# Separate issue order for the vector engine's products in the two lead-in steps, with a revised contraction order for step 1

A Trainium2 kernel in raw Bass, reviewed for correctness before it was run.

## The reference

~~~python
import numpy as np
import jax
import jax.numpy as jnp
def _softmax(x, axis=-1):
    return jax.nn.softmax(x, axis=axis)
def _gelu(x):
    return jax.nn.gelu(x, approximate=True)
def _silu(x):
    return jax.nn.silu(x)
def _sigmoid(x):
    return jax.nn.sigmoid(x)
def _layernorm(x, axis=-1, eps=1e-05):
    m = jnp.mean(x, axis=axis, keepdims=True)
    v = jnp.var(x, axis=axis, keepdims=True)
    return (x - m) / jnp.sqrt(v + eps)
def _scatter_add(tgt, idx, src, axis=0):
    return tgt.at[idx].add(src)
def _segment_sum(src, seg, n):
    return jax.ops.segment_sum(src, seg, n)
kernel_name = 'mk_rec_standalone_d1_rec_r8_55eb64'
def setup_inputs(seed: int=0):
    np.random.seed(seed)
    _w = jnp.asarray
    def _rec_inputs():
        import jax
        import jax.numpy as jnp
        _rk = jax.random.key(seed)
        r_x = -0.000849101 + 1.0004 * jax.random.normal(jax.random.fold_in(_rk, 1), (512, 39, 16), jnp.float32)
        return r_x
    r_x = _rec_inputs()
    def _L0_rec_setup():
        import jax, jax.numpy as jnp
        import numpy as np
        LAYER_SIZES = [128, 128, 128]
        F0 = 39
        D = 16
        B = 256
        key = jax.random.key(seed)
        ks = jax.random.split(key, 4)
        field_nums = [F0, LAYER_SIZES[0] // 2, LAYER_SIZES[1] // 2]
        x = jax.random.normal(ks[0], (B, F0, D), dtype=jnp.float32)
        W0 = jax.random.normal(ks[1], (F0 * field_nums[0], LAYER_SIZES[0]), dtype=jnp.float32) * 0.05
        W1 = jax.random.normal(ks[2], (F0 * field_nums[1], LAYER_SIZES[1]), dtype=jnp.float32) * 0.05
        W2 = jax.random.normal(ks[3], (F0 * field_nums[2], LAYER_SIZES[2]), dtype=jnp.float32) * 0.05
        b0 = jnp.zeros((LAYER_SIZES[0],), jnp.float32)
        b1 = jnp.zeros((LAYER_SIZES[1],), jnp.float32)
        b2 = jnp.zeros((LAYER_SIZES[2],), jnp.float32)
        return {'x': x, 'W0': W0, 'W1': W1, 'W2': W2, 'b0': b0, 'b1': b1, 'b2': b2}
    _L0_rec_all = _L0_rec_setup()
    _L0_rec_in = {k: v for k, v in _L0_rec_all.items() if k in ('W0', 'W1', 'W2', 'b0', 'b1', 'b2')}
    del _L0_rec_all
    return {'r_x': r_x, 'L0_rec_W0': _L0_rec_in['W0'], 'L0_rec_W1': _L0_rec_in['W1'], 'L0_rec_W2': _L0_rec_in['W2'], 'L0_rec_b0': _L0_rec_in['b0'], 'L0_rec_b1': _L0_rec_in['b1'], 'L0_rec_b2': _L0_rec_in['b2']}
def reference(r_x, L0_rec_W0, L0_rec_W1, L0_rec_W2, L0_rec_b0, L0_rec_b1, L0_rec_b2):
    import jax
    import jax.numpy as jnp
    def _L0_rec_ref(x, W0, W1, W2, b0, b1, b2):
        import jax, jax.numpy as jnp
        import numpy as np
        LAYER_SIZES = [128, 128, 128]
        F0 = 39
        D = 16
        B = 256
        Ws = [W0, W1, W2]
        bs = [b0, b1, b2]
        h = x
        outs = []
        n_layers = len(LAYER_SIZES)
        for i, S in enumerate(LAYER_SIZES):
            Fk = h.shape[1]
            Wr = Ws[i].reshape(F0, Fk, S)
            out = jax.nn.relu(jnp.einsum('bfd,bgd,fgs->bsd', x, h, Wr) + bs[i][None, :, None])
            if i != n_layers - 1:
                h, direct = (out[:, :S // 2], out[:, S // 2:])
            else:
                direct = out
            outs.append(direct)
        result = jnp.concatenate(outs, axis=1)
        return jnp.sum(result, axis=-1)
    y = _L0_rec_ref(r_x, L0_rec_W0, L0_rec_W1, L0_rec_W2, L0_rec_b0, L0_rec_b1, L0_rec_b2)
    return y
_drawn_inputs = setup_inputs
def setup_inputs(seed=0):
    import zlib
    import numpy as np
    out = dict(_drawn_inputs(seed))
    spreads = {'L0_rec_b0': (0.0, 0.308), 'L0_rec_b1': (0.0, 0.481), 'L0_rec_b2': (0.0, 0.486)}
    factors = {}
    for name, (base, spread) in spreads.items():
        noise = np.random.default_rng([zlib.crc32(name.encode()), seed]).standard_normal(out[name].shape)
        drawn = base * np.exp(spread * noise) if base else spread * noise
        out[name] = jnp.asarray(drawn.astype(out[name].dtype))
    for name, factor in factors.items():
        out[name] = (out[name] * factor).astype(out[name].dtype)
    return out
~~~

## The kernel before

This version passed the check below.

~~~python
from contextlib import ExitStack
import concourse.bass as bass
from concourse import mybir
F32 = mybir.dt.float32
F32R = mybir.dt.float32r
ALU = mybir.AluOpType
ACT = mybir.ActivationFunctionType
AX_X = mybir.AxisListType.X
FIELDS = 39
DIM = 16
BATCH = 512
SIZE = 128
HALF = SIZE // 2
COLS = BATCH * DIM
N = 512
BLOCKS = COLS // N
PAIRS = BLOCKS // 2
LOOP = 4
assert LOOP % 2 == 0 and (BLOCKS - 4) % LOOP == 0
BB = N // DIM
T0 = -(-FIELDS * (FIELDS - 1) // 2 // 128) + 1
LOW_WEIGHTS = 64
SQUARE_FIELD = [*range(FIELDS), *range(LOW_WEIGHTS - FIELDS), *range(FIELDS), *range(LOW_WEIGHTS - FIELDS, FIELDS)]
T12 = -(-FIELDS // 2)
G = 2
TILES = (T0, T12, T12)
KINDS = ("VPWS", "PWPWPPVPPV", "PPWPVPPWPV")
G12 = len(KINDS[1])
SCHEDULE = "111112100122221001212222"
ORDER_0 = "00W 01W 02W 03W 11W 13W 10W 12W 16W 14W 15P 17W 18P 19V"
ORDER_1 = ("00W 01W 22W 27W 20W 21W 02W 10P 11W 12V 23P 03S 13W 14P 24V 15P 16V 25P 17P 18P 19V "
           "26P 28P 29V")
SPLIT2_AT_1 = 0
UNDER1_AT, UNDER2_AT = (0, 11), (1, 5)
WHOLE_RING, RAW_RING, HI_RING, LO_RING = 4, 4, 6, 4
V_LAG = 2
WARM = 12
XREP_AT = 5
SQUARE_AT = 9
SQUARE_LOW_AT = 12
RELU0_AT = 21
RELU1_AT = 0
RELU2_AT = 3
SUM1_AT = 7
SUM2_AT = 8
assert KINDS[1][-1] == KINDS[2][-1] == "V"
def steps(schedule):
    seen, full = [0, 0, 0], []
    for c in schedule:
        layer = int(c)
        full.append((layer, seen[layer], KINDS[layer][seen[layer]]))
        seen[layer] += 1
    assert seen == [len(k) for k in KINDS]
    return full
STEP = steps(SCHEDULE)
BEGIN = {-1: [(0, g, "W") for g in range(len(KINDS[0]))],
         0: [(int(e[0]), int(e[1]), e[2]) for e in ORDER_0.split()],
         1: [(int(e[0]), int(e[1]), e[2]) for e in ORDER_1.split()]}
def order(j):
    if isinstance(j, int):
        return [e for e in BEGIN.get(j, STEP) if 0 <= j + (1, 0, -1)[e[0]] < BLOCKS]
    return STEP
def before(kinds, j, pos):
    here = sum(e[2] in kinds for e in order(j)[:pos])
    if isinstance(j, int):
        return here + sum(e[2] in kinds for i in range(-1, j) for e in order(i))
    return before(kinds, 3, 0) + (j - 3) * sum(e[2] in kinds for e in STEP) + here
def first_of(j, layer):
    return next(g for l, g, _ in order(j) if l == layer)
def tiles_of(layer, g):
    return range(G * g, min(G * g + G, TILES[layer]))
def rows_of(layer, t):
    if layer == 0:
        return 128 if t < T0 - 1 else len(SQUARE_FIELD)
    return 128
def row_fields():
    fields = [f for f in range(FIELDS) for _ in range(3)]
    return fields + list(range(128 - len(fields)))
def pair_places():
    fields = row_fields()
    room = [[(p, t) for t in range(T0 - 1) for p in range(128) if fields[p] == f] for f in range(FIELDS)]
    held = [[] for _ in range(FIELDS)]
    def put(pair, tried):
        for f in pair:
            if f not in tried:
                tried.add(f)
                if len(held[f]) < len(room[f]):
                    held[f].append(pair)
                    return True
                for other in list(held[f]):
                    if put(other, tried):
                        held[f].remove(other)
                        held[f].append(pair)
                        return True
        return False
    for a in range(FIELDS):
        for b in range(a + 1, FIELDS):
            assert put((a, b), set())
    return [(p, t, f, pair[0] + pair[1] - f) for f in range(FIELDS) for (p, t), pair in zip(room[f], held[f])]
def weight_places():
    place, n = {}, {"split": 0, "whole": 0}
    for layer, g, kind in sorted(STEP):
        for t in tiles_of(layer, g):
            if kind != "W":
                place[layer, t] = n["split"]
                n["split"] += 1
            elif layer:
                place[layer, t] = n["whole"]
                n["whole"] += 1
            else:
                place[layer, t] = t
    return place, n["split"], n["whole"]
PLACE, N_SPLIT, N_WHOLE = weight_places()
SPLIT_TILES = [[t for l, g, k in sorted(STEP) if l == layer and k != "W" for t in tiles_of(l, g)]
               for layer in range(3)]
SPLIT_FROM = [PLACE[layer, ts[0]] for layer, ts in enumerate(SPLIT_TILES)]
SPLIT_COUNT = [len(ts) for ts in SPLIT_TILES]
SPLIT0 = [(PLACE[0, tiles_of(0, g)[0]], tiles_of(0, g)) for g, k in enumerate(KINDS[0]) if k != "W"]
WHOLE_FROM = [None] + [min(PLACE[layer, t] for g, k in enumerate(KINDS[layer]) if k == "W" for t in tiles_of(layer, g))
                       for layer in (1, 2)]
FOLD = (range(0, G), range(G, 2 * G), range(2 * G, T0))
assert sorted(e[:2] for e in BEGIN[1]) == sorted(e[:2] for e in STEP)
assert sorted(e[:2] for e in BEGIN[0]) == sorted(e[:2] for e in STEP if e[0] < 2)
assert len(SPLIT0) > 0 and SPLIT_COUNT[1] <= 16 and SPLIT_COUNT[2] <= 16
def cin(nc, x, x0, w0a, w0b, w0c, w1, w2, w1_whole, w2_whole, b, out):
    with ExitStack() as ctx:
        def sb(name, shape, dt=F32):
            return ctx.enter_context(nc.sbuf_tensor(name, shape, dt))
        def psum(name, shape):
            return ctx.enter_context(nc.psum_tensor(name, shape, F32))
        def sem(name):
            return ctx.enter_context(nc.semaphore(name))
        w0_tail = sb("w0_tail", [128, T0 - 2 * G, SIZE])
        w_whole = sb("w_whole", [128, N_WHOLE, SIZE])
        w_hi = sb("w_hi", [128, N_SPLIT, SIZE], F32R)
        w_lo = sb("w_lo", [128, N_SPLIT, SIZE], F32R)
        bias = sb("bias", [128, 3])
        xfirst = sb("xfirst", [128, 1 + T0, N])
        xshift = xfirst[:, 1:1 + T0, :]
        xwide = sb("xwide", [128, 2, T12, N])
        z_whole = sb("z_whole", [128, WHOLE_RING, G, N])
        z_raw = sb("z_raw", [128, RAW_RING, G, N])
        z_hi = sb("z_hi", [128, HI_RING, G, N], F32R)
        z_lo = sb("z_lo", [128, LO_RING, G, N], F32R)
        squares = sb("squares", [128, N], F32R)
        direct = sb("direct", [128, 2, N])
        last = sb("last", [128, N])
        sums01 = sb("sums01", [128, BATCH])
        sums2 = sb("sums2", [128, BATCH])
        acc = [psum(f"acc{l}", [128, N]) for l in range(3)]
        h = [psum("h0", [128, N]), psum("h1", [128, N])]
        xrep_psum = psum("xrep_psum", [128, N])
        z_psum = psum("z_psum", [128, G, N])
        stage = [None, xwide[:, 1, T12 - 4:T12, :].rearrange("p a (b s) -> p (a b) s", s=SIZE),
                 xwide[:, 1, T12 - 8:T12 - 4, :].rearrange("p a (b s) -> p (a b) s", s=SIZE)]
        xsecond = xwide[:, 1, 0:1 + T0, :]
        w0_head = sums2[:].rearrange("p (t s) -> p t s", s=SIZE)
        zeros = z_hi[:, HI_RING - 1, 0, :]
        w0_parts = z_raw[:].rearrange("p a g n -> p (a g n)")
        w0_part = [w0_parts[:, 2 * ts[0] * SIZE:2 * (ts[-1] + 1) * SIZE].rearrange("p (e t s) -> p e t s", e=2, s=SIZE)
                   for ts in FOLD]
        w0_in = [sem(f"w0_in{k}") for k in range(len(FOLD))]
        w0_folded = sem("w0_folded")
        w_staged = [None, sem("w1_staged"), sem("w2_staged")]
        w_whole_in = [None, sem("w1_whole_in"), sem("w2_whole_in")]
        w_hi_made = sem("w_hi_made")
        w_lo_made = sem("w_lo_made")
        w0_third_made = sem("w0_third_made")
        w1_lo_made = sem("w1_lo_made")
        w2_lo_made = sem("w2_lo_made")
        bias_in = sem("bias_in")
        xfirst_in = sem("xfirst_in")
        xlast_in = sem("xlast_in")
        xfirst_head_in = [sem("xfirst_head_in0"), sem("xfirst_head_in1")]
        xsecond_in = [sem(f"xsecond_in{g}") for g in range(3)]
        xw_in = [[sem(f"xw_in{p}_{g}") for g in range(G12)] for p in range(2)]
        made = {k: sem(f"z_made_{k}") for k in "WPV"}
        hi_made = sem("hi_made")
        lo_made = {"P": sem("lo_made_P"), "V": sem("lo_made_V")}
        square_x_in = sem("square_x_in")
        square_made = sem("square_made")
        square_lo_made = sem("square_lo_made")
        square_used = sem("square_used")
        whole_used = sem("whole_used")
        split_used = sem("split_used")
        xrep_ready = sem("xrep_ready")
        h_ready = [sem("h0_ready"), sem("h1_ready")]
        acc_read = [sem(f"acc_read{l}") for l in range(3)]
        summed = sem("summed")
        zero_set = sem("zero_set")
        zeros_made = sem("zeros_made")
        out_sent = sem("out_sent")
        def step_of(pair, par):
            return 2 * pair + 1 + par
        def slot(kinds, pair, par, pos, ring):
            j = step_of(pair, par)
            return before(kinds, j if isinstance(j, int) else 3 + par, pos) % ring
        for kinds, ring in (("W", WHOLE_RING), ("P", RAW_RING), ("PV", HI_RING), ("PV", LO_RING)):
            assert LOOP * sum(e[2] in kinds for e in STEP) % ring == 0
        def w0_of(ts):
            first, tensor = (0, w0_head) if ts[-1] < 2 * G else (2 * G, w0_tail)
            return tensor[:, ts[0] - first:ts[-1] + 1 - first, :]
        def has_squares(j):
            return not isinstance(j, int) or (0, len(KINDS[0]) - 1, "S") in order(j)
        def place_of(j, layer):
            return [e[:2] for e in order(j)].index((layer, len(KINDS[layer]) - 1))
        def made_all(j, layer):
            at = max(i for i, e in enumerate(order(j)) if e[0] == layer and e[2] != "S")
            kind = order(j)[at][2]
            return made[kind], before(kind, j, at) + 1
        def ready(eng, semaphore, value):
            if not isinstance(value, int) or value > 0:
                eng.wait_ge(semaphore, value)
        def take(eng, z, hi, lo, layer, g):
            n = len(tiles_of(layer, g))
            return eng.tensor_tensor(lo[:, 0:n, :], z[:, 0:n, :], hi[:, 0:n, :].bitcast(F32), ALU.subtract)
        block = ctx.enter_context(nc.Block())
        @block.sync
        def _(sp):
            def load_first(j, landed, slots=range(1 + T0), tile=xfirst):
                src = bass.AP(x0.tensor, x0.offset + 128 * (1 + T0) * N * j + N * slots[0],
                              [[(1 + T0) * N, 128], [1, len(slots) * N]])
                sp.dma_start(tile[:, slots[0]:slots[-1] + 1, :], src).then_inc(landed, 16)
            def load_wide(j, half, g):
                src = bass.AP(x.tensor, x.offset + 128 * T12 * N * j + 128 * G * N * g, [[G * N, 128], [1, G * N]])
                sp.dma_start(xwide[:, half, G * g:G * (g + 1), :], src).then_inc(xw_in[half][g], 16)
            def refill(pair, par):
                j = step_of(pair, par)
                for pos, (layer, g, kind) in enumerate(order(j)):
                    if layer == 0 and g == len(KINDS[0]) - 1 and not (isinstance(j, int) and j + 2 >= BLOCKS):
                        sp.wait_ge(*made_all(j, 0))
                        load_first(j + 2, xfirst_in, range(0, T0))
                        if kind == "S":
                            sp.wait_ge(square_lo_made, before("S", j, pos) + 1)
                        load_first(j + 2, square_x_in, range(T0, 1 + T0))
                    if layer == 2 and not (isinstance(j, int) and j + 1 >= BLOCKS):
                        sp.wait_ge(made[kind], before(kind, j, pos) + 1)
                        load_wide(j + 1, par, g)
            load_first(0, xfirst_head_in[0], range(0, 1 + G))
            sp.dma_start(w0_part[0], w0a).then_inc(w0_in[0], 16)
            sp.dma_start(w0_part[1], w0b).then_inc(w0_in[1], 16)
            load_first(0, xfirst_head_in[1], range(1 + G, 1 + 2 * G))
            sp.dma_start(w0_part[2], w0c).then_inc(w0_in[2], 16)
            sp.dma_start(bias[:], b).then_inc(bias_in, 16)
            load_first(0, xfirst_in, range(1 + 2 * G, T0))
            load_first(0, xlast_in, range(T0, 1 + T0))
            load_first(1, xsecond_in[0], range(0, 1 + G), xsecond)
            load_first(1, xsecond_in[1], range(1 + G, 1 + 2 * G), xsecond)
            load_first(1, xsecond_in[2], range(1 + 2 * G, 1 + T0), xsecond)
            wide = [g for layer, g, _ in order(0) if layer == 1]
            load_wide(0, 0, wide[0])
            sp.dma_start(w_whole[:, 0:WHOLE_FROM[2], :], w1_whole).then_inc(w_whole_in[1], 16)
            load_wide(0, 0, wide[1])
            sp.dma_start(stage[1][:, 0:SPLIT_COUNT[1], :], w1).then_inc(w_staged[1], 16)
            for g in wide[2:]:
                load_wide(0, 0, g)
            sp.wait_ge(*made_all(-1, 0))
            load_first(2, xfirst_head_in[0], range(0, 1 + G))
            sp.dma_start(stage[2][:, 0:SPLIT_COUNT[2], :], w2).then_inc(w_staged[2], 16)
            load_first(2, xfirst_head_in[1], range(1 + G, 1 + 2 * G))
            load_first(2, xfirst_in, range(1 + 2 * G, T0))
            load_first(2, square_x_in, range(T0, 1 + T0))
            sp.dma_start(w_whole[:, WHOLE_FROM[2]:N_WHOLE, :], w2_whole).then_inc(w_whole_in[2], 16)
            sp.wait_ge(*made_all(0, 0))
            for g in range(G12 - 4):
                load_wide(1, 1, g)
            sp.wait_ge(w1_lo_made, 2)
            sp.wait_ge(whole_used, before("W", 1, 0))
            for g in range(G12 - 2, G12):
                load_wide(1, 1, g)
            sp.wait_ge(w2_lo_made, 2)
            sp.wait_ge(whole_used, before("W", 1, 6))
            for g in range(G12 - 4, G12 - 2):
                load_wide(1, 1, g)
            for par in range(2):
                refill(0, par)
            with sp.Fori(1, PAIRS - 2) as pair:
                for par in range(2):
                    refill(pair, par)
            for par in range(2):
                refill(PAIRS - 2, par)
            done = BATCH - BB
            sp.wait_ge(summed, 2 * BLOCKS - 1)
            sp.dma_start(out[0:HALF, :], sums01[HALF:SIZE, :]).then_inc(out_sent, 16)
            sp.dma_start(out[HALF:SIZE, :], sums01[0:HALF, :]).then_inc(out_sent, 16)
            sp.dma_start(out[SIZE:2 * SIZE, 0:done], sums2[:, 0:done]).then_inc(out_sent, 16)
            sp.wait_ge(summed, 2 * BLOCKS + 1)
            sp.dma_start(out[SIZE:2 * SIZE, done:BATCH], sums2[:, done:BATCH]).then_inc(out_sent, 16)
            sp.wait_ge(out_sent, 64)
        @block.vector
        def _(dve):
            def products(pair, par, pos):
                j = step_of(pair, par)
                layer, g, kind = order(j)[pos]
                if kind == "S":
                    return
                n = len(tiles_of(layer, g))
                rows = rows_of(layer, G * g)
                if layer == 0:
                    if isinstance(j, int) and j == -1:
                        if g < len(xfirst_head_in):
                            dve.wait_ge(xfirst_head_in[g], 16)
                        elif g == len(xfirst_head_in):
                            dve.wait_ge(xfirst_in, 16)
                        else:
                            dve.wait_ge(xlast_in, 16)
                    elif isinstance(j, int) and j == 0:
                        if g < len(xsecond_in):
                            dve.wait_ge(xsecond_in[g], 16)
                    elif isinstance(j, int) and j == 1:
                        if g == 0:
                            dve.wait_ge(xrep_ready, 1)
                        if g < len(xfirst_head_in):
                            dve.wait_ge(xfirst_head_in[g], 32)
                        elif g == len(xfirst_head_in):
                            dve.wait_ge(xfirst_in, 32)
                    elif g == 0:
                        dve.wait_ge(xrep_ready, j)
                        dve.wait_ge(xfirst_in, 16 * (j + 1))
                    if isinstance(j, int) and j < 1:
                        tile = xfirst if j < 0 else xsecond
                        in0 = tile[0:rows, 0:1, :].to_broadcast([rows, n, N])
                        in1 = tile[0:rows, 1 + G * g:1 + G * g + n, :]
                    else:
                        in0 = xrep_psum[0:rows, None, :].to_broadcast([rows, n, N])
                        in1 = xshift[0:rows, G * g:G * g + n, :]
                    if g == len(KINDS[0]) - 1:
                        in0 = in1
                elif layer == 1:
                    if g == first_of(j, 1):
                        dve.wait_ge(h_ready[0], 2 * (j + 1))
                    dve.wait_ge(xw_in[1 - par % 2][g], 16 * (pair + par // 2 + par % 2 + 1))
                    in0 = h[0][:, None, :].to_broadcast([128, n, N])
                    in1 = xwide[:, 1 - par % 2, G * g:G * g + n, :]
                else:
                    if g == first_of(j, 2):
                        dve.wait_ge(h_ready[1], 2 * j)
                    in0 = h[1][:, None, :].to_broadcast([128, n, N])
                    in1 = xwide[:, par % 2, G * g:G * g + n, :]
                number = before(kind, j, pos)
                if kind == "W":
                    ready(dve, whole_used, number - WHOLE_RING + 1)
                    dst = z_whole[0:rows, slot("W", pair, par, pos, WHOLE_RING), 0:n, :]
                elif kind == "P":
                    ready(dve, lo_made["P"], number - RAW_RING + 1)
                    dst = z_raw[0:rows, slot("P", pair, par, pos, RAW_RING), 0:n, :]
                else:
                    ready(dve, lo_made["V"], number)
                    dst = z_psum[0:rows, 0:n, :]
                nc.vector.tensor_tensor(dst, in0, in1, ALU.mult).then_inc(made[kind], 1)
            def subtract(pair, par, pos):
                j = step_of(pair, par)
                layer, g, _ = order(j)[pos]
                number = before("PV", j, pos)
                dve.wait_ge(hi_made, number + 1)
                ready(dve, split_used, number - LO_RING + 1)
                take(nc.vector, z_psum,
                     z_hi[:, slot("PV", pair, par, pos, HI_RING)],
                     z_lo[:, slot("PV", pair, par, pos, LO_RING)], layer, g).then_inc(lo_made["V"], 1)
            def sum_direct(j, half):
                dve.wait_ge(acc_read[1], j + 1)
                nc.vector.tensor_reduce(sums01[:, bass.ds(BB * j, BB)],
                                        direct[:, half, :].rearrange("p (b d) -> p b d", d=DIM),
                                        AX_X, ALU.add).then_inc(summed, 1)
            def sum_last(j):
                dve.wait_ge(acc_read[2], j + 1)
                nc.vector.tensor_reduce(sums2[:, bass.ds(BB * j, BB)],
                                        last[:].rearrange("p (b d) -> p b d", d=DIM),
                                        AX_X, ALU.add).then_inc(summed, 1)
            def sum_last_half(k):
                dve.wait_ge(acc_read[2], BLOCKS + k)
                first = BB * (BLOCKS - 1) + BB // 2 * k
                nc.vector.tensor_reduce(sums2[:, first:first + BB // 2],
                                        last[:, N // 2 * k:N // 2 * (k + 1)].rearrange("p (b d) -> p b d", d=DIM),
                                        AX_X, ALU.add).then_inc(summed, 1)
            def step(pair, par):
                j = step_of(pair, par)
                late = []
                if (not isinstance(j, int) or j > 1) and order(j - 1)[-1][2] == "V":
                    late.append((V_LAG - 1, *((pair, par - 1) if par else (pair - LOOP // 2, LOOP - 1)), len(order(j - 1)) - 1))
                for pos, (layer, g, kind) in enumerate(order(j)):
                    while late and (kind == "V" or pos > late[0][0]):
                        subtract(*late.pop(0)[1:])
                    if isinstance(j, int) and (j, pos) == UNDER1_AT:
                        split_under(1, w1_lo_made, len(SPLIT0) + 1)
                    if isinstance(j, int) and (j, pos) == UNDER2_AT:
                        split_under(2, w2_lo_made, len(SPLIT0) + 2)
                    if pos == SUM1_AT and not (isinstance(j, int) and j < 1):
                        sum_direct(j - 1, par % 2)
                    if pos == SUM2_AT and not (isinstance(j, int) and j < 2):
                        sum_last(j - 2)
                    products(pair, par, pos)
                    if kind == "V":
                        late.append((pos + V_LAG, pair, par, pos))
                kept = order(j)[-1][2] == "V" and not (isinstance(j, int) and j == 0)
                for p in late[:-1] if kept else late:
                    subtract(*p[1:])
            def split_under(layer, made_low, hi_count):
                under, n = slice(HALF, 128), SPLIT_COUNT[layer] - 1
                dve.wait_ge(w_hi_made, hi_count)
                nc.vector.tensor_tensor(w_hi[under, SPLIT_FROM[layer] + n, :], stage[layer][under, n, :],
                                        w_hi[under, SPLIT_FROM[layer] + n, :].bitcast(F32),
                                        ALU.subtract).then_inc(made_low, 1)
            def fold(k):
                ts = FOLD[k]
                dve.wait_ge(w0_in[k], 16)
                nc.vector.tensor_tensor(w0_of(ts), w0_part[k][:, 0], w0_part[k][:, 1], ALU.add).then_inc(w0_folded, 1)
            zero = z_whole[:, WHOLE_RING - 1, 0, :]
            nc.vector.memset(zero, 0.0).then_inc(zero_set, 1)
            dve.wait_ge(zero_set, 1)
            nc.vector.tensor_copy(zeros, zero).then_inc(zeros_made, 1)
            dve.wait_ge(zeros_made, 1)
            products(-1, 0, 0)
            fold(0)
            fold(1)
            products(-1, 0, 1)
            fold(2)
            for pos in range(2, len(order(-1))):
                products(-1, 0, pos)
            a, third = SPLIT0[-1][0], slice(LOW_WEIGHTS, LOW_WEIGHTS + FIELDS)
            dve.wait_ge(w_hi_made, len(SPLIT0))
            nc.vector.tensor_tensor(w_hi[third, a, :], w0_of([T0 - 1])[third, 0, :], w_hi[third, a, :].bitcast(F32),
                                    ALU.subtract).then_inc(w0_third_made, 1)
            step(-1, 1)
            for par in range(2):
                step(0, par)
            with dve.Fori(0, (BLOCKS - 4) // LOOP) as turn:
                for par in range(LOOP):
                    step(LOOP // 2 * turn + 1, par)
            for par in range(2):
                step(PAIRS - 1, par)
            subtract(PAIRS - 1, 1, len(order(BLOCKS)) - 1)
            for k in range(2):
                sum_last_half(k)
        @block.gpsimd
        def _(pool):
            def subtract(pair, par, pos):
                j = step_of(pair, par)
                layer, g, _ = order(j)[pos]
                number = before("PV", j, pos)
                if has_squares(j) and not any(e[2] == "P" for e in order(j)[SQUARE_LOW_AT:pos]) and pos >= SQUARE_LOW_AT:
                    pool.wait_ge(square_lo_made, before("S", j, place_of(j, 0)) + 1)
                pool.wait_ge(hi_made, number + 1)
                ready(pool, split_used, number - LO_RING + 1)
                take(nc.gpsimd, z_raw[:, slot("P", pair, par, pos, RAW_RING)],
                     z_hi[:, slot("PV", pair, par, pos, HI_RING)],
                     z_lo[:, slot("PV", pair, par, pos, LO_RING)], layer, g).then_inc(lo_made["P"], 1)
            def square_low(j):
                n = before("S", j, place_of(j, 0))
                pool.wait_ge(lo_made["P"], before("P", j, SQUARE_LOW_AT))
                pool.wait_ge(square_made, 2 * n + 2)
                nc.gpsimd.tensor_tensor(squares[0:FIELDS, :], xshift[0:FIELDS, T0 - 1, :],
                                        squares[0:FIELDS, :].bitcast(F32), ALU.subtract).then_inc(square_lo_made, 1)
            def step(pair, par):
                j = step_of(pair, par)
                for pos, (layer, g, kind) in enumerate(order(j)):
                    if isinstance(j, int) and j == 1 and pos == SPLIT2_AT_1:
                        split_layer(2, len(SPLIT0) + 2).then_inc(w2_lo_made, 1)
                    if pos == SQUARE_LOW_AT and has_squares(j):
                        square_low(j)
                    if kind == "P":
                        subtract(pair, par, pos)
            def split(raw, a, n, rows, hi_count):
                pool.wait_ge(w_hi_made, hi_count)
                return nc.gpsimd.tensor_tensor(w_lo[0:rows, a:a + n, :], raw, w_hi[0:rows, a:a + n, :].bitcast(F32),
                                               ALU.subtract)
            def split_layer(layer, hi_count):
                n = SPLIT_COUNT[layer] - 1
                return split(stage[layer][:, 0:n, :], SPLIT_FROM[layer], n, 128, hi_count)
            for i, (a, ts) in enumerate(SPLIT0[:-1]):
                split(w0_of(ts), a, len(ts), 128, i + 1).then_inc(w_lo_made, 1)
            split_layer(1, len(SPLIT0) + 1).then_inc(w1_lo_made, 1)
            step(-1, 1)
            for par in range(2):
                step(0, par)
            with pool.Fori(0, (BLOCKS - 4) // LOOP) as turn:
                for par in range(LOOP):
                    step(LOOP // 2 * turn + 1, par)
            for par in range(2):
                step(PAIRS - 1, par)
        @block.tensor
        def _(pe):
            def contract(pair, par, pos):
                j = step_of(pair, par)
                layer, g, kind = order(j)[pos]
                ts = tiles_of(layer, g)
                last_g = g == len(KINDS[layer]) - 1
                first_g = g == first_of(j, layer)
                bank = layer
                if isinstance(j, int) and (layer, j) in ((0, 0), (2, BLOCKS)):
                    bank = 2 - layer
                dst = acc[bank][:, :]
                number = before(kind, j, pos)
                def matmul(w, z, t, first, final):
                    rows = rows_of(layer, t)
                    if w is None:
                        weights = w0_of([t])[0:rows, 0, :]
                    else:
                        weights = w[0:rows, PLACE[layer, t] - (SPLIT_FROM[layer] if w is stage[layer] else 0), :]
                    return nc.tensor.matmul(dst, weights, z[0:rows, t - G * g, :],
                                            start=first and first_g and t == G * g,
                                            stop=final and t == TILES[layer] - 1)
                stacked = ts[-1] if layer and last_g else None
                if first_g:
                    if isinstance(j, int) and (layer, j) == (2, 1):
                        pe.wait_ge(acc_read[0], 2)
                    if isinstance(j, int) and layer == 0 and j < 2:
                        ready(pe, acc_read[0], j)
                    elif isinstance(j, int) and (layer, j) == (2, BLOCKS):
                        pe.wait_ge(acc_read[0], BLOCKS)
                    else:
                        ready(pe, acc_read[layer], j + (1, 0, -1)[layer])
                if kind == "W":
                    pe.wait_ge(made["W"], number + 1)
                    z = z_whole[:, slot("W", pair, par, pos, WHOLE_RING)]
                    w = None if layer == 0 else w_whole
                    if layer and isinstance(j, int) and j == layer - 1 and g == first_of(j, layer):
                        pe.wait_ge(w_whole_in[layer], 16)
                    if layer and KINDS[layer][g] != "W":
                        pe.wait_ge(w_staged[layer], 16)
                        w = stage[layer]
                    for t in ts:
                        mm = matmul(w, z, t, True, True)
                    mm.then_inc(whole_used, 1)
                    return
                if isinstance(j, int) and layer == 0 and j in (1, 2):
                    pe.wait_ge(w_lo_made, len(SPLIT0) - 1)
                    pe.wait_ge(w0_third_made, 1)
                if isinstance(j, int) and (layer, j) == (1, 0):
                    pe.wait_ge(w1_lo_made, 2)
                if isinstance(j, int) and (layer, j) == (2, 1):
                    pe.wait_ge(w2_lo_made, 2)
                if kind == "S":
                    pe.wait_ge(square_lo_made, number + 1)
                    matmul(w_hi, squares[:, None, :], ts[0], True, True).then_inc(square_used, 1)
                    return
                pe.wait_ge(hi_made, before("PV", j, pos) + 1)
                hi = z_hi[:, slot("PV", pair, par, pos, HI_RING)]
                for t in ts:
                    matmul(w_hi, hi, t, True, False)
                for t in ts:
                    if t != stacked:
                        matmul(w_lo, hi, t, False, False)
                pe.wait_ge(lo_made[kind], number + 1)
                lo = z_lo[:, slot("PV", pair, par, pos, LO_RING)]
                for t in ts:
                    mm = matmul(w_hi, lo, t, False, True)
                mm.then_inc(split_used, 1)
            def step(pair, par):
                for pos in range(len(order(step_of(pair, par)))):
                    contract(pair, par, pos)
            pe.wait_ge(zeros_made, 1)
            for _ in range(WARM):
                nc.tensor.matmul(acc[2][:, :], zeros[:, 0:SIZE], zeros, start=True, stop=True)
            for pos in range(len(order(-1))):
                if pos < len(FOLD):
                    pe.wait_ge(w0_folded, pos + 1)
                contract(-1, 0, pos)
            step(-1, 1)
            for par in range(2):
                step(0, par)
            with pe.Fori(0, (BLOCKS - 4) // LOOP) as turn:
                for par in range(LOOP):
                    step(LOOP // 2 * turn + 1, par)
            for par in range(2):
                step(PAIRS - 1, par)
        @block.scalar
        def _(act):
            def high_part(pair, par, pos):
                j = step_of(pair, par)
                layer, g, kind = order(j)[pos]
                n = len(tiles_of(layer, g))
                rows = rows_of(layer, G * g)
                act.wait_ge(made[kind], before(kind, j, pos) + 1)
                ready(act, split_used, before("PV", j, pos) - HI_RING + 1)
                if kind == "P":
                    src = z_raw[0:rows, slot("P", pair, par, pos, RAW_RING), 0:n, :]
                else:
                    src = z_psum[0:rows, 0:n, :]
                nc.scalar.copy(z_hi[0:rows, slot("PV", pair, par, pos, HI_RING), 0:n, :], src).then_inc(hi_made, 1)
            def relu(dst, src, layer, rows):
                return nc.scalar.activation(dst, src, ACT.Relu, bias=bias[rows, layer:layer + 1])
            def wait_acc(layer, j):
                at = place_of(j, layer)
                if order(j)[at][2] == "W":
                    act.wait_ge(whole_used, before("W", j, at) + 1)
                elif order(j)[at][2] == "S":
                    act.wait_ge(square_used, before("S", j, at) + 1)
                else:
                    act.wait_ge(split_used, before("PV", j, at) + 1)
            def copy_xrep(j):
                if isinstance(j, int) and j == 1:
                    act.wait_ge(xfirst_head_in[0], 32)
                else:
                    act.wait_ge(xfirst_in, 16 * (j + 1))
                if not isinstance(j, int) or j > 1:
                    act.wait_ge(*made_all(j - 1, 0))
                nc.scalar.copy(xrep_psum[:], xfirst[:, 0, :]).then_inc(xrep_ready, 1)
            def square(j):
                n, rows = before("S", j, place_of(j, 0)), len(SQUARE_FIELD)
                act.wait_ge(square_x_in, 16 * (n + 1))
                ready(act, square_used, n)
                nc.scalar.activation(squares[0:rows, :], xshift[0:rows, T0 - 1, :], ACT.Square).then_inc(square_made, 1)
            def square_whole(j):
                act.wait_ge(square_made, 2 * before("S", j, place_of(j, 0)) + 1)
                nc.scalar.activation(xshift[0:FIELDS, T0 - 1, :], xshift[0:FIELDS, T0 - 1, :],
                                     ACT.Square).then_inc(square_made, 1)
            def relu0(j, half):
                wait_acc(0, j)
                if not isinstance(j, int) or j >= 0:
                    act.wait_ge(*made_all(j, 1))
                a = acc[2 if isinstance(j, int) and j == 0 else 0]
                relu(h[0][0:HALF, :], a[0:HALF, :], 0, slice(0, HALF)).then_inc(h_ready[0], 1)
                relu(h[0][HALF:, :], a[0:HALF, :], 0, slice(0, HALF)).then_inc(h_ready[0], 1)
                relu(direct[HALF:, half, :], a[HALF:, :], 0, slice(HALF, SIZE)).then_inc(acc_read[0], 1)
            def relu1(j, half):
                wait_acc(1, j - 1)
                if not isinstance(j, int) or j > 1:
                    act.wait_ge(*made_all(j - 1, 2))
                a = acc[1]
                relu(h[1][0:HALF, :], a[HALF:, :], 1, slice(HALF, SIZE)).then_inc(h_ready[1], 1)
                relu(h[1][HALF:, :], a[HALF:, :], 1, slice(HALF, SIZE)).then_inc(h_ready[1], 1)
                relu(direct[0:HALF, half, :], a[0:HALF, :], 1, slice(0, HALF)).then_inc(acc_read[1], 1)
            def relu2(j):
                wait_acc(2, j - 1)
                relu(last[:], acc[2][:, :], 2, slice(0, SIZE)).then_inc(acc_read[2], 1)
            def relu2_half(k):
                cols = slice(N // 2 * k, N // 2 * (k + 1))
                wait_acc(2, BLOCKS)
                relu(last[:, cols], acc[0][:, cols], 2, slice(0, SIZE)).then_inc(acc_read[2], 1)
            def step(pair, par):
                j = step_of(pair, par)
                def has(low, high):
                    return not isinstance(j, int) or low <= j <= high
                for pos, (layer, g, kind) in enumerate(order(j)):
                    if pos == XREP_AT and has(2, BLOCKS - 2):
                        copy_xrep(j)
                    if pos == SQUARE_AT and has(1, BLOCKS - 2):
                        square(j)
                    if pos == SQUARE_AT + 1 and has(1, BLOCKS - 2):
                        square_whole(j)
                    if pos == RELU0_AT and has(1, BLOCKS - 2):
                        relu0(j, par % 2)
                    if isinstance(j, int) and j == 1 and pos == SPLIT2_AT_1:
                        split_layer(2)
                    if pos == RELU1_AT and has(1, BLOCKS):
                        relu1(j, par % 2)
                    if pos == RELU2_AT and has(2, BLOCKS):
                        relu2(j)
                    if kind in "PV":
                        high_part(pair, par, pos)
                if isinstance(j, int) and j == 0:
                    copy_xrep(1)
                    relu0(j, par % 2)
            def split(raw, a, n, rows):
                nc.scalar.copy(w_hi[0:rows, a:a + n, :], raw).then_inc(w_hi_made, 1)
            def split_layer(layer):
                act.wait_ge(w_staged[layer], 16)
                split(stage[layer][:, 0:SPLIT_COUNT[layer], :], SPLIT_FROM[layer], SPLIT_COUNT[layer], 128)
            act.wait_ge(w0_folded, len(FOLD))
            for a, ts in SPLIT0:
                split(w0_of(ts), a, len(ts), 128)
            act.wait_ge(bias_in, 16)
            relu0(-1, 0)
            split_layer(1)
            step(-1, 1)
            for par in range(2):
                step(0, par)
            with act.Fori(0, (BLOCKS - 4) // LOOP) as turn:
                for par in range(LOOP):
                    step(LOOP // 2 * turn + 1, par)
            for par in range(2):
                step(PAIRS - 1, par)
            for k in range(2):
                relu2_half(k)
def kernel(r_x, L0_rec_W0, L0_rec_W1, L0_rec_W2, L0_rec_b0, L0_rec_b1, L0_rec_b2):
    import numpy as np
    import concourse.bacc as bacc
    from concourse.bass_utils import run_bass_kernel_spmd
    x = np.asarray(r_x).transpose(1, 0, 2).reshape(FIELDS, BLOCKS, N).transpose(1, 0, 2)
    w0 = np.asarray(L0_rec_W0).reshape(FIELDS, FIELDS, SIZE)
    w0a = np.zeros((128, T0, SIZE), np.float32)
    w0b = np.zeros((128, T0, SIZE), np.float32)
    x0 = np.zeros((BLOCKS, 128, 1 + T0, N), np.float32)
    x0[:, :, 0] = x[:, row_fields()]
    for p, t, own, other in pair_places():
        x0[:, p, 1 + t] = x[:, other]
        w0a[p, t] = w0[own, other]
        w0b[p, t] = w0[other, own]
    for p, f in enumerate(SQUARE_FIELD):
        x0[0 if p < FIELDS else 2:, p, T0] = x[0 if p < FIELDS else 2:, f]
        w0a[p, T0 - 1] = w0[f, f]
    pairs = [(t, T12 + t if t < T12 - 1 else t) for t in range(T12)]
    def tiled(w):
        w = w.reshape(FIELDS, HALF, SIZE)
        return w[pairs].reshape(T12, 128, SIZE).transpose(1, 0, 2)
    def some(w, layer, whole):
        return w[:, [t for g, k in enumerate(KINDS[layer]) if (k == "W") == whole for t in tiles_of(layer, g)]]
    def swapped(w):
        return np.concatenate([w[..., HALF:], w[..., :HALF]], axis=-1)
    w1 = tiled(swapped(np.asarray(L0_rec_W1)))
    w2 = tiled(np.asarray(L0_rec_W2))
    arrays = {
        "x": np.repeat(x[:, pairs].reshape(BLOCKS, G12, G, 2, N).transpose(0, 1, 3, 2, 4), HALF, axis=2),
        "x0": x0,
        **{name: np.stack([w0a[:, ts[0]:ts[-1] + 1], w0b[:, ts[0]:ts[-1] + 1]], axis=1)
           for name, ts in zip(("w0a", "w0b", "w0c"), FOLD)},
        "w1": some(w1, 1, False),
        "w2": some(w2, 2, False),
        "w1_whole": some(w1, 1, True),
        "w2_whole": some(w2, 2, True),
        "b": np.stack([np.asarray(L0_rec_b0), swapped(np.asarray(L0_rec_b1)), np.asarray(L0_rec_b2)], axis=1),
    }
    arrays = {k: np.ascontiguousarray(v) for k, v in arrays.items()}
    nc = bacc.Bacc("TRN2", target_bir_lowering=False, num_devices=1,
                   dynamic_dma_scratch_size=1024)
    args = [nc.dram_tensor(k, v.shape, F32, kind="ExternalInput").ap() for k, v in arrays.items()]
    out = nc.dram_tensor("out", (2 * SIZE, BATCH), F32, kind="ExternalOutput").ap()
    cin(nc, *args, out)
    r = run_bass_kernel_spmd(nc, [arrays], core_ids=[0])
    return np.ascontiguousarray(r.results[0]["out"].T)
~~~

## The change

The vector engine gets its own product order for steps 0 and 1 (`PRODUCTS_0`, `PRODUCTS_1`), while the other engines keep `ORDER_0` and `ORDER_1`. Products of kind P, which need no free slot of the `z_whole` ring, are moved ahead of W products that would stall on it. Group 21 becomes a split product, 02W moves ahead of layer 2 in step 1, and the first wide loads follow the new product order. Within each kind the sequence is unchanged, so ring slots and semaphore counts still come from `before`.

~~~diff
--- before.py
+++ after.py
@@ -27,10 +27,13 @@
 KINDS = ("VPWS", "PWPWPPVPPV", "PPWPVPPWPV")
 G12 = len(KINDS[1])
 SCHEDULE = "111112100122221001212222"
 ORDER_0 = "00W 01W 02W 03W 11W 13W 10W 12W 16W 14W 15P 17W 18P 19V"
-ORDER_1 = ("00W 01W 22W 27W 20W 21W 02W 10P 11W 12V 23P 03S 13W 14P 24V 15P 16V 25P 17P 18P 19V "
+ORDER_1 = ("00W 01W 02W 22W 27W 20W 21P 10P 11W 12V 23P 03S 13W 14P 24V 15P 16V 25P 17P 18P 19V "
            "26P 28P 29V")
+PRODUCTS_0 = "00W 01W 02W 03W 11W 13W 10W 12W 15P 16W 14W 18P 17W 19V"
+PRODUCTS_1 = ("00W 01W 02W 21P 22W 27W 20W 10P 11W 12V 23P 03S 13W 14P 24V 15P 16V 25P 17P 18P 19V "
+              "26P 28P 29V")
 SPLIT2_AT_1 = 0
 UNDER1_AT, UNDER2_AT = (0, 11), (1, 5)
 WHOLE_RING, RAW_RING, HI_RING, LO_RING = 4, 4, 6, 4
 V_LAG = 2
@@ -55,8 +58,13 @@
 STEP = steps(SCHEDULE)
 BEGIN = {-1: [(0, g, "W") for g in range(len(KINDS[0]))],
          0: [(int(e[0]), int(e[1]), e[2]) for e in ORDER_0.split()],
          1: [(int(e[0]), int(e[1]), e[2]) for e in ORDER_1.split()]}
+def turns(j):
+    if j == 0 or j == 1:
+        names = (ORDER_0, ORDER_1)[j].split()
+        return [names.index(e) for e in (PRODUCTS_0, PRODUCTS_1)[j].split()]
+    return range(len(order(j)))
 def order(j):
     if isinstance(j, int):
         return [e for e in BEGIN.get(j, STEP) if 0 <= j + (1, 0, -1)[e[0]] < BLOCKS]
     return STEP
@@ -246,9 +254,9 @@
             load_first(0, xlast_in, range(T0, 1 + T0))
             load_first(1, xsecond_in[0], range(0, 1 + G), xsecond)
             load_first(1, xsecond_in[1], range(1 + G, 1 + 2 * G), xsecond)
             load_first(1, xsecond_in[2], range(1 + 2 * G, 1 + T0), xsecond)
-            wide = [g for layer, g, _ in order(0) if layer == 1]
+            wide = [order(0)[pos][1] for pos in turns(0) if order(0)[pos][0] == 1]
             load_wide(0, 0, wide[0])
             sp.dma_start(w_whole[:, 0:WHOLE_FROM[2], :], w1_whole).then_inc(w_whole_in[1], 16)
             load_wide(0, 0, wide[1])
             sp.dma_start(stage[1][:, 0:SPLIT_COUNT[1], :], w1).then_inc(w_staged[1], 16)
@@ -377,9 +385,10 @@
                 j = step_of(pair, par)
                 late = []
                 if (not isinstance(j, int) or j > 1) and order(j - 1)[-1][2] == "V":
                     late.append((V_LAG - 1, *((pair, par - 1) if par else (pair - LOOP // 2, LOOP - 1)), len(order(j - 1)) - 1))
-                for pos, (layer, g, kind) in enumerate(order(j)):
+                for pos in turns(j) if isinstance(j, int) else range(len(order(j))):
+                    kind = order(j)[pos][2]
                     while late and (kind == "V" or pos > late[0][0]):
                         subtract(*late.pop(0)[1:])
                     if isinstance(j, int) and (j, pos) == UNDER1_AT:
                         split_under(1, w1_lo_made, len(SPLIT0) + 1)
~~~

## The check

The check is the build for the chip, then a run in the instruction-level simulator with its race detector on. The run must end, and the outputs must be finite and agree with the reference within bounds. The ways it can end:

A. it passes
B. a data race: two accesses to the same memory (SBUF, PSUM or DRAM) that nothing orders, a PSUM bank conflict among them
C. a semaphore race: a wait that different increments can meet, or an increment or clear that is not ordered with a wait and can change what the wait sees
D. deadlock or hang: instructions wait on each other for ever, whether the build finds the cycle, the simulator stops, or the run times out
E. NaN or inf turns up in an output or on the way
F. wrong values: finite, but they differ from the reference by more than the check allows
G. a read of memory that was never written or still holds another tile's data, or an access out of bounds
H. the build refuses the kernel: no space, an operand or instruction that the hardware rules do not allow, or a check of the builder such as low-precision accumulation
I. the chip stops the program with an error

## The review, before the run

**Counts per kind.** Correctness needs W, P and V products each to be made in the order their consumers expect.
- Step 0 W is 00 01 02 03 11 13 10 12 16 14 17 in both lists. P is 15, 18 and V is 19.
- Step 1 W is 00 01 02 22 27 20 11 13 in both lists. P starts 21, 10, 23, 14 in both, and V agrees.
- `products` still receives the position in `order(j)`, so `number`, `slot` and `made[kind]` agree with PE, ACT and Pool. Safe.

**Rings.** Changing 21 from W to P shifts later W and PV counts by one. Every engine derives them through `before`, and the loop assertions depend only on `STEP`. Safe.

**Weights for 21P.** PE waits `w2_lo_made` for 2 before any split group of layer 2 in step 1. Pool's `split_layer(2)` and DVE's `split_under` at position 5 supply the two. Neither depends on PE reaching 21P. Safe.

**Staging memory.** SP waits `whole_used` for `before("W", 1, 6)` = 15 + 6 = 21. That includes 20W, now the only group reading `stage[2]`. Safe.

**xfirst and xrep.** 02W waits `xfirst_in` for 32. `made_all(1, 0)` resolves to 02W, the last layer 0 product in both lists. Safe.

**Deadlock.**
- 15P and 18P in step 0 are P numbers 0 and 1 and need no ring wait.
- 17W has number 14 and needs `whole_used` 11, which PE reaches at 10W.
- `split_under(1)` needs `w_hi_made` 4, and ACT reaches that without these products.
- 16V in step 1 needs a load gated on 20W, which PE does earlier. No cycle found.

**`late` list.** Positions run backwards only before the first V of a step, so the lag logic is unaffected.

**h[1] in step 1: the place that deserves the least trust.** DVE's only wait for layer 2's input is `if g == first_of(j, 2): dve.wait_ge(h_ready[1], 2 * j)`. `first_of` walks `order(j)`. In the new `ORDER_1` the first layer 2 entry is 22W, so `first_of(1, 2)` is 2.

`PRODUCTS_1` runs 00W 01W 02W 21P 22W. DVE therefore reaches 21P first with g = 1, skips the wait, and reads `in0 = h[1][:, None, :]`. The `h_ready[1]` wait comes one product later, at 22W.

Other waits do not close this hole:
- 21P has P number 2, so the `lo_made["P"]` wait is for 2 - 4 + 1 = -1 and is omitted.
- 00W waits `xrep_ready` 1, which ACT posts in `copy_xrep(1)`, before `relu0(0)`, `split_layer(2)` and `relu1(1)`.
- 02W has W number 17 and waits `whole_used` 14, meaning PE finished 14W of step 0. `relu1(1)` needs 19V of step 0, through `split_used`.
- The `xfirst` loads are issued by SP and do not depend on `relu1`.
- DVE waits on `acc_read[1]` only in `sum_direct`, at position 7, after 21P.

The reverse direction is open too. `relu1` waits for `made_all(j - 1, 2)` only when j > 1, so at j = 1 ACT writes h1 without regard to DVE's read. No happens-before path joins ACT's two writes of h1 and DVE's read in either direction, and both touch the same PSUM bank.

**Which symptom comes first.** `relu1(1)` is the first writer of h1.
- If PE's backlog delays `relu1`, 21P reads NaN fill and that could be reported first.
- If 01W and 02W are held by their x loads, queued behind the `w2` load, the read lands during or after the write. Values may then be right while the accesses remain unordered.

The estimated times are close. The race detector should object in either interleaving, unless a check on NaN or unwritten memory stops the run earlier.

**Numerics.** The hi/lo split for group 21 is the one used in steady state. Shapes and dtypes are unchanged.

Chances: A 3, B 70, C 1, D 3, E 11, F 2, G 8, H 1, I 1.

Forecast: B

## The result

The version failed with a data race.

~~~text
PsumBankConflict: PSUM bank conflict (core 0): DVE READ(h1) and the earlier Activation WRITE(h1) both use PSUM bank 4, partitions 0-31, and nothing orders them: the earlier instruction is Activation instruction #16 and engine DVE is only synchronized with Activation instructions through #11. Two engines may not access one 2048-byte PSUM bank within the same 32-partition quadrant at the same time, reads included and whether or not their bytes overlap (here partitions 0-63 on Activation and 0-127 on DVE): the bank is one single-ported RAM per partition and the hardware does not arbitrate. On trn2 the NEFF runs to completion and NRT reports TRAINIUM_NC_ERROR_TYPE_PSUM_COLLISION (NRT_EXEC_COMPLETED_WITH_ERR, code 1004), a colliding read can return corrupted data and a colliding Activation or DVE write is mostly dropped; measured for every pairing of a PE write, an Activation read or write and a DVE read or write in one block, clean across quadrants and across banks. Order the two with a semaphore wait, or put them on different banks. (neuron-cc's scheduler fences such pairs, in a pass concourse does not run; Tile serializes the accesses to each PSUM bank.)
Prior Instruction I-3654 : ACT Activation wait:S[split_used]>=3 out=[dt.float32@h1_set:[[512, 64], [1, 512]]] in=[dt.float32@acc1_set+32768:[[512, 64], [1, 512]], dt.float32@bias_set+193:[[3, 64], [1, 1]], 1, 0] func=ActivationFunctionType.Relu  update:S[h1_ready]++1
Current Instruction I-488 : DVE TensorTensor out=[dt.float32@z_raw_set+2048:[[4096, 128], [1, 1024]]] in=[dt.float32@h1_set:[[512, 128], [0, 2], [1, 512]], dt.float32@xwide_set+1024:[[20480, 128], [1, 1024]]] op=AluOpType.mult  update:S[z_made_P]++1
~~~

## The repair

A later version passed the same check. Against the failing version:

~~~diff
--- before.py
+++ after.py
@@ -60,7 +60,7 @@
          0: [(int(e[0]), int(e[1]), e[2]) for e in ORDER_0.split()],
          1: [(int(e[0]), int(e[1]), e[2]) for e in ORDER_1.split()]}
 def turns(j):
-    if j == 0 or j == 1:
+    if isinstance(j, int) and j in (0, 1):
         names = (ORDER_0, ORDER_1)[j].split()
         return [names.index(e) for e in (PRODUCTS_0, PRODUCTS_1)[j].split()]
     return range(len(order(j)))
@@ -75,6 +75,8 @@
     return before(kinds, 3, 0) + (j - 3) * sum(e[2] in kinds for e in STEP) + here
 def first_of(j, layer):
     return next(g for l, g, _ in order(j) if l == layer)
+def first_made(j, layer):
+    return next(order(j)[pos][1] for pos in turns(j) if order(j)[pos][0] == layer)
 def tiles_of(layer, g):
     return range(G * g, min(G * g + G, TILES[layer]))
 def rows_of(layer, t):
@@ -335,13 +337,13 @@
                     if g == len(KINDS[0]) - 1:
                         in0 = in1
                 elif layer == 1:
-                    if g == first_of(j, 1):
+                    if g == first_made(j, 1):
                         dve.wait_ge(h_ready[0], 2 * (j + 1))
                     dve.wait_ge(xw_in[1 - par % 2][g], 16 * (pair + par // 2 + par % 2 + 1))
                     in0 = h[0][:, None, :].to_broadcast([128, n, N])
                     in1 = xwide[:, 1 - par % 2, G * g:G * g + n, :]
                 else:
-                    if g == first_of(j, 2):
+                    if g == first_made(j, 2):
                         dve.wait_ge(h_ready[1], 2 * j)
                     in0 = h[1][:, None, :].to_broadcast([128, n, N])
                     in1 = xwide[:, par % 2, G * g:G * g + n, :]
@@ -386,7 +388,7 @@
                 late = []
                 if (not isinstance(j, int) or j > 1) and order(j - 1)[-1][2] == "V":
                     late.append((V_LAG - 1, *((pair, par - 1) if par else (pair - LOOP // 2, LOOP - 1)), len(order(j - 1)) - 1))
-                for pos in turns(j) if isinstance(j, int) else range(len(order(j))):
+                for pos in turns(j):
                     kind = order(j)[pos][2]
                     while late and (kind == "V" or pos > late[0][0]):
                         subtract(*late.pop(0)[1:])
~~~

## Which parts matter

Each of these was run through the same check:

- the repair without its part at lines 338 to 338 (from `if g == first_of(j, 1):`) of the failing version: passed the check
- the repair without its part at lines 389 to 389 (from `for pos in turns(j) if isinstance(j, int) else range(len(order(j))):`) of the failing version: passed the check
- only the part of the repair at lines 389 to 389 (from `for pos in turns(j) if isinstance(j, int) else range(len(order(j))):`) of the failing version: was refused by the build ("ValueError: Cannot take boolean of RuntimeValue at compile time! Try & or | instead /   line 298, in cin: @block.vector /   line 438, in _: step(LOOP // 2 * turn + 1, par)")
- the repair without its part at lines 63 to 63 (from `if j == 0 or j == 1:`) of the failing version: was refused by the build ("ValueError: Cannot take boolean of RuntimeValue at compile time! Try & or | instead /   line 300, in cin: @block.vector /   line 440, in _: step(LOOP // 2 * turn + 1, par)")
- only the part of the repair at lines 63 to 63 (from `if j == 0 or j == 1:`) of the failing version: failed with a data race, as before
- only the part of the repair at lines 78 to 78 (from `def tiles_of(layer, g):`) of the failing version: failed with a data race, as before

## Why

**Cause.** The new product order for step 1 separates the order in which DVE makes products from `order(1)`, but the guard on layer 2's input still follows `order(1)`. Before layer 2, DVE waits for the h1 tensor only here:

`if g == first_of(j, 2): dve.wait_ge(h_ready[1], 2 * j)` (printed on two lines)

`first_of` walks `order(j)`. In `ORDER_1` the first layer 2 entry is 22W, so `first_of(1, 2)` is 2. `PRODUCTS_1` begins 00W 01W 02W 21P 22W, so DVE reaches layer 2 first with g = 1. It skips the wait and reads `in0 = h[1][:, None, :]`. The wait for `h_ready[1]` to reach 2 follows one product later, at 22W. In the version before, DVE followed `order(1)`, so the first layer 2 product and the guarded one were both 22W.

**The message, matched to code.**
- The DVE instruction writes `z_raw_set+2048`. 21P is P number 2, after 15P and 18P of step 0, so its slot is 2, and 2 × 1024 = 2048. Its input `xwide_set+1024` is half 0, group 1.
- The Activation instruction is the first write of `relu1(1, ...)`: output h1 partitions 0-63, input acc1 from partition 64. Its wait `split_used` >= 3 is 19V of step 0.
- Leaving waits out and counting from one, Activation issues three layer 0 weight splits, three writes of `relu0(-1, 0)`, `split_layer(1)`, three high parts in step 0, and then `copy_xrep(1)` as #11. The three writes of `relu0(0)` are #12 to #14, `split_layer(2)` is #15, and the first write of `relu1` is #16.
- DVE's latest tie to Activation is `dve.wait_ge(xrep_ready, 1)` at 00W, which is #11. Nothing covers #12 to #16.

The P ring gives no help. 21P would need `lo_made["P"]` at 2 - 4 + 1 = -1, so `ready` emits no wait.

**The repair.** `first_made` finds the first group of a layer in `turns(j)`, which is the order DVE uses. With it in the layer 2 test, the wait for 2 stands before 21P. Both h1 halves are then written before any layer 2 product of step 1 reads them. This is a cure: the two accesses become ordered. PE still uses `first_of` for `start`, correctly, because PE contracts in `order(j)`.

**The parts.**
- The layer 2 test together with the definition of `first_made` carries the cure. The definition alone still raced. The layer 2 test was not run separately.
- `if isinstance(j, int) and j in (0, 1):` has nothing to do with the race, and alone it still raced. It is needed because `first_made`, like the simplified `for pos in turns(j):`, calls `turns` with a loop value inside `Fori`; the refused run held both calls. Without it the build refused the repair with "Cannot take boolean of RuntimeValue at compile time!". The failing version never met this, since its one call that could see a loop value was guarded by `isinstance`.
- The layer 1 test is not needed; the repair passed without it. Both orders begin layer 1 with 11W in step 0 and 10P in step 1, so both helpers return the same group there.
- The simplified `for pos in turns(j):` is not needed either; the repair passed without it. Alone it was refused by the build.

The smallest repair is therefore the helper, the `turns` guard and the layer 2 test. That exact subset was not run.

**Not settled.** The message calls the Activation write the earlier instruction. The run stopped there, so whether 21P would have seen a complete h1 in both halves, and whether the outputs would have been right, is not shown.

## On a chip

Yes, it could do harm: the PSUM page of the Trainium skill says that VectorE and ScalarE accesses to one bank and quadrant at the same time raise PSUM_COLLISION, that colliding reads mostly return wrong data, and that a write colliding with a read was measured to land intact. If the accesses did not overlap but the read came first, the code shows that group 21's product for block 0 would be made from whatever h1 held before. Which of these would occur on a chip was not run.

## The review in hindsight

The review found the fault and forecast the right letter. The deciding step was comparing the helper's order with DVE's order: "`first_of` walks `order(j)`. In the new `ORDER_1` the first layer 2 entry is 22W, so `first_of(1, 2)` is 2", set against `PRODUCTS_1`. It then ruled out the other possible orderings from the code, among them the omitted ring wait and `copy_xrep(1)` standing before `relu1(1)`. The tool's "through #11" agrees with that second point exactly.

One point stayed loose. "The estimated times are close" gives no estimates, so the choice between B and an earlier NaN or unwritten read (11 and 8 in the chances) rested on judgement. The run showed the Activation write first.

## What to carry to other kernels

When one engine is given an issue order of its own, recheck every guard placed on "the first" or "the last" item of a group, and compute that item from the order of the engine whose accesses it stands for: the waiting engine's own order for a wait that must precede its first read, the producing engine's order for a wait until its last product is made. An unchanged sequence within each kind kept ring slots and semaphore values in step here, but it does not keep a wait ahead of the first reader. Where two engines walk different orders, keep a separate helper for each, as with `first_of` for PE's `start` and `first_made` for DVE's wait. A helper that becomes callable with a loop value must not take a Python boolean of a comparison on it, and can check `isinstance(j, int)` first as here; the build refused the unguarded test.
